# A change to a kernel

A Trainium2 kernel in raw Bass for eight cores. Each change is traced through the code before it is run; then its result is given, and at the end why.

## The inputs

From the reference program:

~~~python
kernel_name = 'mk_prb_d1_jaxref_r8_a3f553'
~~~

The reference program's inputs, by name, type and shape, before any split over the cores:

~~~text
L0_attn_hidden_states: float32 [2, 2048, 128]
L0_attn_Wqkv: float32 [128, 384]
L0_attn_bqkv: float32 [384]
L0_attn_Wout: float32 [128, 128]
L0_attn_bout: float32 [128]
L0_ffn_Wqkv: float32 [6, 128, 3072]
L0_ffn_q_scale: float32 [6, 64]
L0_ffn_k_scale: float32 [6, 64]
L0_ffn_Wo: float32 [6, 1024, 128]
L0_ffn_ln_g: float32 [6, 128]
L0_ffn_ln_b: float32 [6, 128]
L0_ffn_W1: float32 [6, 128, 682]
L0_ffn_b1: float32 [6, 682]
L0_ffn_W2: float32 [6, 341, 128]
L0_ffn_b2: float32 [6, 128]
~~~

## The kernel

This version passes the check below. Parts that the changes do not touch are left out, as marked.

~~~python
import math
from collections import namedtuple
from contextlib import ExitStack
import numpy as np
import concourse.bass as bass
from concourse import mybir
P = 128
BATCH, SEQ, D = 2, 2048, 128
DEPTH, HEADS, DH = 6, 16, 64
INNER = HEADS * DH
WIN = 32
WINS = P // WIN
HALF = DH // 2
# ... lines 14 to 16 left out
FROWS = [P, P, FF - 2 * P]
NH, NDH, NM = 16, 8, 64
NL = SEQ // NM
PINV_ITERS = 6
PAIRS = NH // 2
EPS = 1e-5
CORES = 8
PER_BATCH = CORES // BATCH
REACH = 2 + WIN
SLAB_TILES = 5
SLAB = SLAB_TILES * P
HALO_TILES = 1
LOCAL = HALO_TILES + SLAB_TILES
OWN = -(-(SEQ - SLAB) // (PER_BATCH - 1))
assert OWN + REACH * (DEPTH - 1) <= SLAB
ENDS = [min(SLAB + i * OWN, SEQ) for i in range(PER_BATCH)]
BT = SEQ // P
LN_TILES = BT + LOCAL
CHUNK = 4 * P
CHUNKS = SEQ // CHUNK
UH = HEADS // 2
UW = UH * DH
# ... lines 39 to 43 left out
C_ROT = 0
C_IDENT = C_ROT + 4 * LOCAL * DH
C_DECAY = C_IDENT + P
C_EARLIER = C_DECAY + 1
C_HEAD = C_EARLIER + 1
C_PAIR = C_HEAD + NH
C_MASK = C_PAIR + 2 * NDH
# ... lines 51 to 62 left out
def constants(core):
    first = core % PER_BATCH == 0
# ... lines 65 to 92 left out
def after(eng, sem, n):
    if n >= 0:
        eng.wait_ge(sem, n + 1)
def run_steps(step, n_units, lag, unit, lead=0):
# ... lines 97 to 101 left out
def plain_unit(g):
    return Unit(g, 0, g, g % 2, 0, g)
def final_unit(layer):
    return 2 * (FIRST[layer + 1] if layer + 1 < DEPTH else N_TILES) - 1 if layer >= 0 else -1
def program(nc, hid, slab, a_wqkv, a_bqkv, a_wout, a_bout, wqkv, q_scale, k_scale, wo, ln_g, ln_b, w1, b1, w2, b2,
            const, out):
    fp32, bf16 = mybir.dt.float32, mybir.dt.bfloat16
    part = mybir.dt.float32r
    ALU, ACT, AX = mybir.AluOpType, mybir.ActivationFunctionType, mybir.AxisListType
    ctx = ExitStack()
    with ctx:
        def sb(name, shape, dt=fp32, scope=ctx):
            return scope.enter_context(nc.sbuf_tensor(name, shape, dt))
        def sem(name):
            return ctx.enter_context(nc.semaphore(name))
        psum = ctx.enter_context(nc.psum_tensor("psum", [P, 8 * 512], fp32))
        bank = [psum[:, i * 512:(i + 1) * 512] for i in range(8)]
        xa = sb("xa", [P, LOCAL * P + 1])
        att = sb("att", [P, SLAB_TILES, D])
        consts = sb("consts", [P, C_MASK])
        rot = consts[:, C_ROT:C_IDENT].rearrange("p (k t d) -> p k t d", k=4, t=LOCAL)
        ident = consts[:, C_IDENT:C_IDENT + P]
        decay = consts[:, C_DECAY:C_DECAY + 1]
        earlier = consts[:, C_EARLIER:C_EARLIER + 1]
        identb = sb("identb", [P, P], bf16)
        mask = sb("mask", [P, 2, UW], bf16)
# ... lines 128 to 134 stand in the diff
        stage = sb("stage", [P, STAGES, PIECE])
        wqkv_hi, wqkv_lo = sb("wqkv_hi", [P, 2, 3 * INNER], part), sb("wqkv_lo", [P, 2, 3 * INNER], part)
        w1_sb = sb("w1_sb", [P, 2, 2 * FF])
        w2_sb = sb("w2_sb", [P, 2, FK, D])
# ... lines 139 to 154 left out
        def make_table(layer, k):
            for hf in range(2):
                dst, src = slice(hf * HALF, (hf + 1) * HALF), (hf + k) % 2
# ... lines 158 to 161 left out
        qTa = sb("qTa", [P, SLAB])
        klb = sb("klb", [P, NH, NM])
# ... lines 164 to 167 left out
        awout = sb("awout", [P, D])
        with ExitStack() as ny:
            xb = sb("xb", [P, SEQ], scope=ny)
            xq = sb("xq", [P, SLAB], scope=ny)
            xl = sb("xl", [P, NM], scope=ny)
            a_land, a_in = sem("a_land"), sem("a_in")
# ... lines 174 to 185 stand in the diff
            a_bias, a_lp, a_ql, a_klo = (sem(n) for n in ("a_bias", "a_lp", "a_ql", "a_klo"))
            a_k_mm, a_kT, a_v_mm, a_vT, a_vtr, a_v = (sem(n) for n in ("a_k_mm", "a_kT", "a_v_mm", "a_vT", "a_vtr", "a_v"))
            a_q, a_qT = sem("a_q"), sem("a_qT")
            Q_PARTS = [slice(i, min(i + CHUNK, SLAB)) for i in range(0, SLAB, CHUNK)]
            with ExitStack() as scope:
                xtok = sb("xtok", [P, LN_TILES, D], scope=scope)
# ... lines 192 to 217 stand in the diff
                        for k in range(FK):
                            for at, off in ((B_VAL, 0), (B_GATE, FF)):
# ... lines 220 to 225 left out
                        with nc.allow_non_contiguous_dma(reason="a few per-feature parameters"):
                            for dst, src in loads:
                                sp.dma_start(dst, src).then_inc(p_in, 16)
                        for i in range(STAGES):
                            load_wqkv(sp, 0, i)
# ... lines 231 to 251 stand in the diff
                        def moments(n):
                            first, end = BATCHES[n]
                            b, done = slice(first, end), STATS * n + end
                            for k in range(first, end):
                                nc.vector.bn_stats(stats[:, k, :], xtok[:, k, :]).then_inc(s_stat, 1)
                            dve.wait_ge(s_stat, done)
                            nc.vector.tensor_tensor(mean[:, b], stats[:, b, 1], stats[:, b, 4], ALU.add).then_inc(s_stat, 1)
                            nc.vector.tensor_tensor(diff[:, b], stats[:, b, 1], stats[:, b, 4], ALU.subtract).then_inc(s_stat, 1)
                            nc.vector.tensor_tensor(var[:, b], stats[:, b, 2], stats[:, b, 5], ALU.add).then_inc(s_stat, 1)
                            dve.wait_ge(s_stat, done + 3)
                            nc.vector.tensor_scalar(mean[:, b], mean[:, b], 0.5, None, ALU.mult).then_inc(s_stat, 1)
                            nc.vector.tensor_tensor(diff[:, b], diff[:, b], diff[:, b], ALU.mult).then_inc(s_stat, 1)
                            nc.vector.tensor_scalar(var[:, b], var[:, b], 1.0 / D, EPS, ALU.mult, ALU.add).then_inc(s_stat, 1)
# ... lines 265 to 273 stand in the diff
                            nc.vector.scalar_tensor_tensor(out=sq[:, b], in0=sq[:, b], scalar=-0.5, in1=var[:, b], op0=ALU.mult,
                                                           op1=ALU.mult).then_inc(s_newton, 1)
                            dve.wait_ge(s_newton, 3 * n + 2)
# ... lines 277 to 322 stand in the diff
                            act.wait_ge(s_ln, 2 * n + 1)
                            nc.scalar.activation(small[:, 4, b], small[:, 3, b], ACT.Exp, scale=-0.5).then_inc(s_ln, 1)
                        def put(n):
                            first, count = GROUPS[n]
                            after(act, s_tr, n)
                            src = bank[n % 2][:, 0:count * P]
                            if first < BT:
                                nc.scalar.copy(xb[:, first * P:(first + count) * P], src).then_inc(s_put, 1)
                                return
                            at = (first - BT) * P
                            nc.scalar.copy(xa[rows(0), at:at + count * P], src[rows(0), :])
                            nc.scalar.copy(xa[rows(1), at + 1:at + 1 + count * P], src[rows(1), :])
# ... lines 335 to 425 stand in the diff
                    n = k // 2
# ... lines 427 to 452 stand in the diff
                                .then_inc(r_max, 1)
                        def row_copy(c):
                            after(dve, n_tr, c)
                            nc.vector.tensor_copy(nT[:, c % 2, :], z_bank(c)[:, 2 * P:4 * P]).then_inc(n_row, 1)
# ... lines 457 to 460 left out
                        def landmarks_max():
# ... lines 462 to 465 left out
                            nc.vector.tensor_tensor(e2[:, :, :], s2, m2[:, :].unsqueeze(2).broadcast_to([P, PAIRS, NM]),
                                                    ALU.subtract).then_inc(c_x, 1)
                        def landmarks_norm():
                            dve.wait_ge(c_x, 4)
                            nc.vector.tensor_reduce(d2[:, :], e2[:, :, :], AX.X, ALU.add).then_inc(c_x, 1)
                            dve.wait_ge(c_x, 5)
                            nc.vector.reciprocal(m2[:, :], d2[:, :]).then_inc(c_x, 1)
# ... lines 473 to 491 stand in the diff
                                landmarks_norm()
                            if h == 2:
                                nc.vector.tensor_reduce(pick[:, :, :], ident.rearrange("p (g a c) -> p a c g", g=4, a=2), AX.X, ALU.add)\
# ... lines 495 to 499 left out
                    def _(act):
                        def exponent(h):
# ... lines 502 to 504 left out
                            nc.scalar.activation(eT[:, h % 2, :, :], psum[:, b * 512:(b + 2) * 512].rearrange("p (i k) -> p i k", i=2), ACT.Exp)\
                                .then_inc(t_e, 1)
# ... lines 507 to 512 stand in the diff
                                act.wait_ge(c_x, 3)
                                nc.scalar.activation(e2[:, :, :], e2[:, :, :], ACT.Exp).then_inc(c_x, 1)
# ... lines 515 to 518 left out
                    def _(pe):
                        def by_rows(k, n):
                            c, s, g = unit_of(k)
                            r, p = slice(32 * g, 32 * g + 32), 2 * g + s
                            if n == 0:
                                after(pe, r_max, k - 2 if k >= 8 else k - 6)
                            q, kk = (qlb_hi, kT_hi) if n == 0 else (qlb_hi, kT_lo) if n == 1 else (qlb_lo, kT_hi)
                            return nc.tensor.matmul(row_bank(k)[:, :], q[r, 2 * p:2 * p + 2, :].rearrange("p h m -> p (h m)"),
                                                    kk[r, c * CHUNK:(c + 1) * CHUNK], start=(n == 0), stop=(n == 2))
# ... lines 528 to 540 left out
                        def products(h):
                            c, half = h // 4, h % 2
                            after(pe, t_e, h)
                            for a in range(2):
                                t = 4 * c + 2 * (h % 4 // 2) + a
                                for i in range(2):
                                    for s in range(2):
                                        n = 2 * i + s
                                        last = nc.tensor.matmul(
                                            z_bank(c)[32 * n:32 * n + 32, half * P:(half + 1) * P], vt[:, t, 4 * half + n, :],
                                            eT[:, h % 2, i, a * 2 * P + s * P:a * 2 * P + (s + 1) * P],
                                            start=False, stop=True, skip_group_check=True)
                            last.then_inc(t_z, 1)
# ... lines 554 to 559 stand in the diff
                                nc.tensor.matmul(z_bank(c)[:, (2 + s) * P:(3 + s) * P], nmz[:, c, s, :], identb[:, :], start=True, stop=True)
                            nc.tensor.matmul(z_bank(c)[:, 0:2 * P], zero[:, :], nmz[:, c, :, :].rearrange("p s c -> p (s c)"),
                                             start=True, stop=True).then_inc(n_tr, 1)
                        def z_turn(c):
                            after(pe, z_c, c)
# ... lines 565 to 583 stand in the diff
                            for n in range(7):
                                for i in range(2):
# ... lines 586 to 596 stand in the diff
                                products(h - 1)
# ... lines 598 to 601 left out
            with ExitStack() as inner:
# ... lines 603 to 607 left out
                with nc.Block() as block:
# ... lines 609 to 653 left out
                    def _(pool):
                        for i in range(PIECES):
                            c = slice(i * PIECE, (i + 1) * PIECE)
                            pool.wait_ge(w_in[i % STAGES], 16 * (i // STAGES + 1))
                            nc.gpsimd.tensor_copy(wqkv_hi[:, 0, c], stage[:, i % STAGES, :]).then_inc(w_high, 1)
# ... lines 659 to 664 stand in the diff
                            nc.gpsimd.tensor_scalar(wout2[:, a, :], awout[:, :], parity[:, a:a + 1], None, ALU.mult)
# ... lines 666 to 722 left out
        with ExitStack() as scope:
# ... lines 724 to 743 left out
            xn = buf("xn", [P, P])
# ... lines 745 to 792 left out
            with nc.Block() as block:
# ... lines 794 to 882 left out
                    def step(at):
                        run(q_normal, at(1))
                        run(k_sine, at(1))
                        run(k_normal, at(1))
                        run(low_and_tables, at(0))
                        run(q_sine, at(0))
                        run(x_low, first_half(at(-1)))
                        run(p_normal, at(2))
# ... lines 891 to 996 left out
                    def step(at):
                        run(gelu, tile(at(8)))
                        run(w_high_part, at(0))
                        run(k_halo, at(1))
                        run(q_square, at(0))
                        run(exponent, at(2))
                        run(k_square, at(0))
                        run(x_high, first_half(at(-1)))
                        run(q_copy, at(1))
                        run(xn_copy, tile(at(7)))
                        run(p_copy, at(3))
                        run(k_copy, at(1))
                        run(ffn_root, tile(at(6)))
                        run(o_copy, at(4))
                        run(qk_root, at(0))
                        run(v_copy, at(0))
# ... lines 1013 to 1043 left out
                    def maximum(u):
                        after(dve, s_mm, u.g)
                        after(dve, sub_done, u.g - 2)
                        nc.vector.tensor_reduce(sm[:, u.half, :], s_view, AX.X, ALU.max).then_inc(max_done, 1)
# ... lines 1048 to 1178 left out
                    def step(at):
                        run(maximum, at(2))
                        run(hidden, tile(at(8)))
                        run(ffn_moments, tile(at(6)))
                        run(ffn_aggregate, tile(at(6)))
                        run(subtract, at(2))
                        run(ffn_normal, tile(at(7)))
                        run(ffn_variance, tile(at(6)))
                        run(ffn_add, tile(at(8)))
                        run(q_rotate, at(0))
                        run(squares, at(0))
                        run(denominators, at(2))
                        run(attention_add, tile(at(5)))
                        run(reciprocals, at(2))
                        run(guard, at(0))
                        run(k_rotate, at(0))
                        newton(at(0), tile(at(6)))
# ... lines 1196 to 1212 left out
                def _(pe):
# ... lines 1214 to 1253 left out
                    def value(u):
                        pe.wait_ge(w1_in[u.layer % 2], 16 * (u.layer // 2 + 1))
                        after(pe, f2_xT, u.n)
                        after(pe, oT_ready, min(u.g + 3, N_UNITS - 1))
                        up(u, bO, 0, f2_val)
# ... lines 1259 to 1338 left out
                    def own_scores(t):
                        after(pe, v_raw, N_UNITS - 1)
# ... lines 1341 to 1348 stand in the diff
                        after(pe, sub_done, N_UNITS - 1)
                        after(pe, d_add, t - 1)
# ... lines 1351 to 1369 left out
                    def step(at):
                        run(k_turn, at(2))
                        run(v_project, at(1))
                        run(gate, tile(at(8)))
                        run(scores, at(2))
                        run(value, tile(at(8)))
                        run(x_turn, tile(at(6)))
                        run(k_project, at(0))
                        run(q_project, at(0))
                        run(ffn_out, tile(at(8)))
                        run(p_turn, at(3))
                        run(xn_turn, tile(at(7)))
                        run(q_turn, at(1))
                        run(weighted, at(4))
                        run(project_out, at(5))
# ... lines 1385 to 1409 left out
shared["L0_ffn_Wo"].reshape(DEPTH, HEADS // 2, P, D).transpose(0, 2, 1, 3))
    in_maps = []
    for core in range(CORES):
        batch, end = x[core // PER_BATCH], ENDS[core % PER_BATCH]
        start = end - SLAB - HALO_TILES * P
        before = np.zeros((max(-start, 0), D), x.dtype)
        slab = np.concatenate([before, batch[max(start, 0):end]])
# ... lines 1417 to 1424 left out
    for core in range(CORES):
# ... lines 1426 to 1429 left out
~~~

## The check

Each version is built for the chip and then run in the instruction-level simulator with its race detector on. The run must end, and the outputs must be finite and agree with the reference within bounds. A version can fail by a data race, a semaphore race, a deadlock, NaN or inf, wrong values, a read of memory that it has not written, or a refusal by the build. The simulator fills memory that was never written with NaN and refuses most reads of bytes that still belong to an earlier tile. The race detector takes semaphore waits and drains, with what follows from them, as order. Queue order serves between TensorE's matmuls and transposes, except in the row-tile case below; on another engine it does not order a compute instruction's write after an earlier compute instruction's read, whatever the distance. It also counts as data races, when nothing orders them, two engines on one PSUM bank and 32-partition quadrant, reads included; two matmuls from different row tiles of one tiling mode into one bank and quadrant; and two Pool instructions in which different Q7 cores both read or both write the same 16 partitions, the cores being counted from each operand's start partition. A wait on an engine's compute instruction covers its earlier compute instructions. Most reads of SBUF or PSUM bytes last written under another tensor's name are refused, padding included.

## Change 1, to the kernel above

~~~diff
--- before.py
+++ after.py
@@ -128,7 +128,7 @@
         scales = sb("scales", [P, 2, DEPTH, DH])
         par = sb("par", [P, DEPTH, B_ALL])
         par_halo = sb("par_halo", [P, 1])
-        x_in, c_in, m_in, p_in, s_init = sem("x_in"), sem("c_in"), sem("m_in"), sem("p_in"), sem("s_init")
+        x_in, c_in, m_in, p_in, r_in, s_init = (sem(n) for n in ("x_in", "c_in", "m_in", "p_in", "r_in", "s_init"))
         s_stat, s_ln, s_norm, s_tr, s_put, f_par = (sem(n) for n in ("s_stat", "s_ln", "s_norm", "s_tr", "s_put", "f_par"))
         def rows(h):
             return slice(64 * h, 64 * h + 64)
@@ -174,12 +174,17 @@
             aw = sb("aw", [P, 3 * D], scope=ny)
             ab = sb("ab", [P, 3], scope=ny)
             about = sb("about", [P, D], scope=ny)
-            kT = sb("kT_a", [P, 2, CHUNK], scope=ny)
+            mask32 = sb("mask32", [P, 2 * UW], scope=ny)
+            o_in, x_att = sem("o_in"), sem("x_att")
             kT_hi, kT_lo = sb("kT_hi", [P, SEQ], part, scope=ny), sb("kT_lo", [P, SEQ], part, scope=ny)
             vt = sb("vt_a", [P, BT, PAIRS, 32], scope=ny)
             vTc = sb("vTc", [P, 2, CHUNK], scope=ny)
             ql, kl = sb("ql", [P, NM], scope=ny), sb("kl", [P, NM], scope=ny)
-            qlb = sb("qlb", [P, NH, NM], scope=ny)
+            ql_hi, ql_lo, kl_hi, kl_lo = (sb(n, [P, NM], part, scope=ny) for n in ("ql_hi", "ql_lo", "kl_hi", "kl_lo"))
+            heads = consts[:, C_HEAD:C_HEAD + NH].unsqueeze(2).broadcast_to([P, NH, NM])
+            NLC = CHUNK // NL
+            ones, zero = sb("ones", [P, P], bf16, scope=ny), sb("zero", [P, P], bf16, scope=ny)
+            nmz = sb("nmz", [P, CHUNKS, 2, P], bf16, scope=ny)
             qlb_hi, qlb_lo = sb("qlb_hi", [P, NH, NM], part, scope=ny), sb("qlb_lo", [P, NH, NM], part, scope=ny)
             zb = sb("zb", [P, PAIRS, 2 * NDH], scope=ny)
             qscale = 1.0 / math.sqrt(NDH)
@@ -192,26 +197,27 @@
                 stats = sb("stats0", [P, LN_TILES, 6], scope=scope)
                 small = sb("small0", [P, 6, LN_TILES], scope=scope)
                 xn = sb("xn0", [P, 2, 4, D], scope=scope)
-                mask32 = sb("mask32", [P, 2 * UW], scope=scope)
                 GROUPS = [(4 * i, 4) for i in range(CHUNKS)] + [(BT, 4), (BT + 4, LOCAL - 4)]
-                BATCHES = [(0, 8), (8, LN_TILES)]
+                BATCHES = [(0, 4), (4, BT), (BT, LN_TILES)]
                 STATS = 7
-                x_first, x_zero, s_newton = sem("x_first"), sem("x_zero"), sem("s_newton")
+                x_first, x_slab, x_zero, s_newton = sem("x_first"), sem("x_slab"), sem("x_zero"), sem("s_newton")
+                a_split, s_slab = sem("a_split"), sem("s_slab")
                 with nc.Block() as block:
                     @block.sync
                     def _(sp):
                         src = hid.rearrange("(n p) d -> p n d", p=P)
-                        sp.dma_start(xtok[:, 0:8, :], src[:, 0:8, :]).then_inc(x_first, 16)
-                        sp.dma_start(xtok[:, 8:BT, :], src[:, 8:BT, :]).then_inc(x_in, 16)
-                        sp.dma_start(xtok[:, BT:, :], slab.rearrange("(n p) d -> p n d", p=P)).then_inc(x_in, 16)
-                        sp.dma_start(consts[:, :], const[:, 0:C_MASK]).then_inc(c_in, 16)
-                        sp.dma_start(mask32[:, :], const[:, C_MASK:]).then_inc(m_in, 16)
+                        sp.dma_start(xtok[:, 0:4, :], src[:, 0:4, :]).then_inc(x_first, 16)
+                        sp.dma_start(consts[:, C_IDENT:], const[:, C_IDENT:C_MASK]).then_inc(c_in, 16)
                         sp.dma_start(aw[:, :], a_wqkv).then_inc(a_in, 16)
                         with nc.allow_non_contiguous_dma(reason="a few per-feature parameters"):
                             sp.dma_start(ab[:, :], a_bqkv.rearrange("(k p) -> p k", p=P)).then_inc(a_in, 16)
-                        sp.dma_start(awout[:, :], a_wout).then_inc(a_in, 16)
-                        sp.dma_start(about[:, :], a_bout.partition_broadcast(P)).then_inc(a_in, 16)
-                        sp.wait_ge(c_in, 16)
+                        sp.dma_start(xtok[:, 4:BT, :], src[:, 4:BT, :]).then_inc(x_in, 16)
+                        sp.dma_start(xtok[:, BT:, :], slab.rearrange("(n p) d -> p n d", p=P)).then_inc(x_slab, 16)
+                        sp.dma_start(mask32[:, :], const[:, C_MASK:]).then_inc(m_in, 16)
+                        sp.dma_start(awout[:, :], a_wout).then_inc(o_in, 16)
+                        sp.dma_start(about[:, :], a_bout.partition_broadcast(P)).then_inc(o_in, 16)
+                        sp.dma_start(att[:, :, :], slab[HALO_TILES * P:, :].rearrange("(n p) d -> p n d", p=P)).then_inc(x_att, 16)
+                        sp.dma_start(consts[:, 0:C_IDENT], const[:, 0:C_IDENT]).then_inc(r_in, 16)
                         loads = []
                         for k, src in ((0, q_scale), (1, k_scale)):
                             loads.append((scales[:, k, :, :], src.partition_broadcast(P)))
@@ -231,21 +237,27 @@
                         load_w1(sp, 0)
                         load_wo(sp, 0)
                         load_w2(sp, 0)
-                        sp.wait_ge(a_in, 64)
                     @block.gpsimd
                     def _(pool):
                         nc.gpsimd.memset(xa[64:P, 0:1], 0.0).then_inc(x_zero, 1)
                         pool.wait_ge(x_zero, 1)
                         nc.gpsimd.memset(par[:, :, :], 0.0).then_inc(f_par, 1)
+                        nc.gpsimd.memset(zero[:, :], 0.0)
+                        nc.gpsimd.memset(nmz[:, :, :, :], 0.0).then_inc(s_init, 1)
+                        nc.gpsimd.memset(ones[:, :], 1.0)
                         nc.gpsimd.memset(vt[:, :, :, 2 * NDH:], 1.0)
-                        for n in range(CHUNKS):
-                            after(pool, a_kT, n)
-                            c = slice(n * CHUNK, (n + 1) * CHUNK)
-                            nc.gpsimd.tensor_tensor(kT_lo[:, c], kT[:, n % 2, :], kT_hi[:, c], ALU.subtract).then_inc(a_klo, 1)
-                        pool.wait_ge(a_in, 64)
-                        pool.wait_ge(s_init, 3)
-                        nc.gpsimd.tensor_tensor(att[:, :, :], att[:, :, :], about[:, :].unsqueeze(1).broadcast_to([P, SLAB_TILES, D]),
-                                                ALU.add).then_inc(a_bias, 1)
+                        pool.wait_ge(c_in, 16)
+                        nc.gpsimd.tensor_copy(identb[:, :], ident)
+                        pool.wait_ge(s_newton, 3 * len(BATCHES))
+                        for g in (4, 5):
+                            at, count = GROUPS[g]
+                            after(pool, s_tr, g - 2)
+                            for t in range(at, at + count):
+                                last = nc.gpsimd.tensor_scalar(xn[:, g % 2, t - at, :], xtok[:, t, :], small[:, 0, t:t + 1], small[:, 4, t:t + 1],
+                                                               ALU.subtract, ALU.mult)
+                            last.then_inc(s_slab, 1)
+                        pool.wait_ge(a_split, 2)
+                        nc.gpsimd.tensor_tensor(qlb_lo[:, :, :], ql_lo[:, :].unsqueeze(1).broadcast_to([P, NH, NM]), heads, ALU.mult)
                     @block.vector
                     def _(dve):
                         mean, var, diff, r, sq = (small[:, k, :] for k in (0, 1, 2, 4, 5))
@@ -265,9 +277,8 @@
                             dve.wait_ge(s_stat, done + 6)
                             nc.vector.scalar_tensor_tensor(out=var[:, b], in0=diff[:, b], scalar=0.25, in1=var[:, b], op0=ALU.mult,
                                                            op1=ALU.add).then_inc(s_stat, 1)
-                        def normalise(n):
-                            first, end = BATCHES[n]
-                            b = slice(first, end)
+                        def deviations(n):
+                            b = slice(*BATCHES[n])
                             dve.wait_ge(s_ln, 2 * (n + 1))
                             nc.vector.tensor_tensor(sq[:, b], r[:, b], r[:, b], ALU.mult).then_inc(s_newton, 1)
                             dve.wait_ge(s_newton, 3 * n + 1)
@@ -277,46 +288,65 @@
                             nc.vector.scalar_tensor_tensor(out=r[:, b], in0=sq[:, b], scalar=1.5, in1=r[:, b], op0=ALU.add,
                                                            op1=ALU.mult).then_inc(s_newton, 1)
                             dve.wait_ge(s_newton, 3 * n + 3)
-                            for g, (at, count) in enumerate(GROUPS):
-                                if not first <= at < end:
-                                    continue
-                                after(dve, s_tr, g - 2)
-                                for j in range(count):
-                                    t = at + j
-                                    last = nc.vector.tensor_scalar(xn[:, g % 2, j, :], xtok[:, t, :], mean[:, t:t + 1],
-                                                                   r[:, t:t + 1], ALU.subtract, ALU.mult)
-                                last.then_inc(s_norm, 1)
+                        def normalise(g):
+                            at, count = GROUPS[g]
+                            after(dve, s_tr, g - 2)
+                            for t in range(at, at + count):
+                                last = nc.vector.tensor_scalar(xn[:, g % 2, t - at, :], xtok[:, t, :], mean[:, t:t + 1],
+                                                               r[:, t:t + 1], ALU.subtract, ALU.mult)
+                            last.then_inc(s_norm, 1)
+                        def k_rest(n):
+                            after(dve, a_kT, n)
+                            c = slice(n * CHUNK, (n + 1) * CHUNK)
+                            nc.vector.scalar_tensor_tensor(out=kT_lo[:, c], in0=bank[2 + n % 2][:, :], scalar=ab[:, 1:2], in1=kT_hi[:, c],
+                                                           op0=ALU.add, op1=ALU.subtract).then_inc(a_klo, 1)
+                        def land(n):
+                            after(dve, s_put, n)
+                            m = slice(n * NM // CHUNKS, (n + 1) * NM // CHUNKS)
+                            nc.vector.tensor_reduce(xl[:, m], xb[:, n * CHUNK:(n + 1) * CHUNK].rearrange("p (m l) -> p m l", l=NL), AX.X, ALU.add)\
+                                .then_inc(a_land, 1)
                         dve.wait_ge(x_first, 16)
                         moments(0)
-                        dve.wait_ge(x_in, 32)
+                        deviations(0)
+                        normalise(0)
+                        dve.wait_ge(a_in, 32)
+                        nc.vector.tensor_scalar(ab[:, 0:1], ab[:, 0:1], qscale, None, ALU.mult).then_inc(a_ql, 1)
+                        dve.wait_ge(x_in, 16)
                         moments(1)
-                        normalise(0)
+                        deviations(1)
                         normalise(1)
-                        dve.wait_ge(s_put, CHUNKS)
-                        nc.vector.tensor_reduce(xl[:, :], xb[:, :].rearrange("p (m l) -> p m l", l=NL), AX.X, ALU.add).then_inc(a_land, 1)
-                        dve.wait_ge(c_in, 16)
-                        nc.vector.tensor_copy(identb[:, :], ident).then_inc(s_init, 1)
-                        dve.wait_ge(m_in, 16)
-                        nc.vector.tensor_copy(mask[:, :, :].rearrange("p a b -> p (a b)"), mask32[:, :]).then_inc(s_init, 1)
-                        nc.vector.tensor_copy(att[:, :, :], xtok[:, BT + HALO_TILES:, :]).then_inc(s_init, 1)
-                        dve.wait_ge(a_in, 64)
-                        nc.vector.tensor_scalar(ab[:, 0:1], ab[:, 0:1], qscale, None, ALU.mult).then_inc(a_land, 1)
-                        dve.wait_ge(a_land, 2)
+                        dve.wait_ge(x_slab, 16)
+                        moments(2)
+                        k_rest(0)
+                        land(0)
+                        normalise(2)
+                        deviations(2)
+                        k_rest(1)
+                        normalise(3)
+                        land(1)
+                        k_rest(2)
+                        land(2)
+                        land(3)
+                        dve.wait_ge(a_lp, 1)
+                        dve.wait_ge(a_ql, 1)
+                        nc.vector.tensor_scalar(ql[:, :], bank[2][:, 0:NM], qscale / NL, ab[:, 0:1], ALU.mult, ALU.add).then_inc(a_ql, 1)
+                        dve.wait_ge(a_ql, 2)
+                        nc.vector.tensor_copy(ql_hi[:, :], ql[:, :]).then_inc(a_split, 1)
+                        dve.wait_ge(a_split, 1)
+                        nc.vector.tensor_tensor(ql_lo[:, :], ql[:, :], ql_hi[:, :], ALU.subtract).then_inc(a_split, 1)
+                        nc.vector.tensor_tensor(qlb_hi[:, :, :], ql_hi[:, :].unsqueeze(1).broadcast_to([P, NH, NM]), heads, ALU.mult)
+                        k_rest(3)
                         dve.wait_ge(a_lp, 2)
-                        nc.vector.tensor_scalar(ql[:, :], bank[2][:, 0:NM], qscale / NL, ab[:, 0:1], ALU.mult, ALU.add).then_inc(a_ql, 1)
                         nc.vector.tensor_scalar(kl[:, :], bank[4][:, 0:NM], 1.0 / NL, ab[:, 1:2], ALU.mult, ALU.add).then_inc(a_ql, 1)
-                        dve.wait_ge(a_ql, 2)
-                        heads = consts[:, C_HEAD:C_HEAD + NH].unsqueeze(2).broadcast_to([P, NH, NM])
-                        nc.vector.tensor_tensor(qlb[:, :, :], ql[:, :].unsqueeze(1).broadcast_to([P, NH, NM]), heads, ALU.mult)\
-                            .then_inc(a_ql, 1)
                         dve.wait_ge(a_ql, 3)
-                        nc.vector.tensor_copy(qlb_hi[:, :, :], qlb[:, :, :]).then_inc(a_ql, 1)
-                        dve.wait_ge(a_ql, 4)
-                        nc.vector.tensor_tensor(qlb_lo[:, :, :], qlb[:, :, :], qlb_hi[:, :, :], ALU.subtract).then_inc(a_ql, 1)
+                        nc.vector.tensor_copy(kl_hi[:, :], kl[:, :]).then_inc(a_split, 1)
+                        dve.wait_ge(a_split, 3)
+                        nc.vector.tensor_tensor(kl_lo[:, :], kl[:, :], kl_hi[:, :], ALU.subtract)
                     @block.scalar
                     def _(act):
                         nc.scalar.preload_act_table_set("natural_log_exp_and_others")
-                        for n, (first, end) in enumerate(BATCHES):
+                        def roots(n):
+                            first, end = BATCHES[n]
                             b = slice(first, end)
                             act.wait_ge(s_stat, end + STATS * (n + 1))
                             nc.scalar.activation(small[:, 3, b], small[:, 1, b], ACT.Ln).then_inc(s_ln, 1)
@@ -335,91 +365,111 @@
                             skip = HALO_TILES * P if at == 0 else 0
                             q_at = at + skip - HALO_TILES * P
                             nc.scalar.copy(xq[:, q_at:q_at + count * P - skip], src[:, skip:]).then_inc(s_put, 1)
-                        act.wait_ge(a_in, 64)
-                        def step(at):
-                            u = at(0)
-                            if u:
-                                after(act, a_k_mm, u.g)
-                                after(act, a_klo, u.g - 2)
-                                nc.scalar.activation(kT[:, u.slot, :], bank[2 + u.slot][:, :], ACT.Identity, bias=ab[:, 1:2])
-                                nc.scalar.activation(kT_hi[:, u.n * CHUNK:(u.n + 1) * CHUNK], bank[2 + u.slot][:, :], ACT.Identity,
-                                                     bias=ab[:, 1:2]).then_inc(a_kT, 1)
-                                after(act, a_v_mm, u.g)
-                                after(act, a_vtr, u.g - 2)
-                                nc.scalar.activation(vTc[:, u.slot, :], bank[4 + u.slot][:, :], ACT.Identity,
-                                                     bias=ab[:, 2:3]).then_inc(a_vT, 1)
-                            u = at(1)
-                            if u:
-                                after(act, a_vtr, u.g)
-                                nc.scalar.copy(vt[:, u.n * 4:u.n * 4 + 4, :, 0:2 * NDH],
-                                               bank[6 + u.slot][:, :].rearrange("p (a n d) -> p a n d", a=4, n=PAIRS))\
-                                    .then_inc(a_v, 1)
-                        for n in range(len(GROUPS)):
-                            put(n)
-                            step(lambda k: plain_unit(n - 1 - k) if 0 <= n - 1 - k < CHUNKS else None)
-                        act.wait_ge(a_land, 2)
-                        for k, c in enumerate(Q_PARTS):
-                            after(act, a_q, k)
-                            nc.scalar.activation(qTa[:, c], bank[k][:, 0:c.stop - c.start], ACT.Identity, scale=qscale, bias=ab[:, 0:1])\
-                                .then_inc(a_qT, 1)
+                        def key(n):
+                            after(act, a_k_mm, n)
+                            nc.scalar.activation(kT_hi[:, n * CHUNK:(n + 1) * CHUNK], bank[2 + n % 2][:, :], ACT.Identity,
+                                                 bias=ab[:, 1:2]).then_inc(a_kT, 1)
+                        def value(n):
+                            after(act, a_v_mm, n)
+                            after(act, a_vtr, n - 2)
+                            nc.scalar.activation(vTc[:, n % 2, :], bank[4 + n % 2][:, :], ACT.Identity, bias=ab[:, 2:3]).then_inc(a_vT, 1)
+                        def value_rows(n):
+                            after(act, a_vtr, n)
+                            nc.scalar.copy(vt[:, n * 4:n * 4 + 4, :, 0:2 * NDH],
+                                           bank[6][:, :].rearrange("p (a n d) -> p a n d", a=4, n=PAIRS)).then_inc(a_v, 1)
+                        roots(0)
+                        put(0)
+                        act.wait_ge(a_in, 32)
+                        roots(1)
+                        key(0)
+                        value(0)
+                        put(1)
+                        roots(2)
+                        value_rows(0)
+                        key(1)
+                        value(1)
+                        put(2)
+                        value_rows(1)
+                        key(2)
+                        value(2)
+                        put(3)
+                        value_rows(2)
+                        key(3)
+                        value(3)
+                        put(4)
+                        value_rows(3)
+                        put(5)
                     @block.tensor
                     def _(pe):
-                        pe.wait_ge(c_in, 16)
-                        def step(at):
-                            u = at(0)
-                            if u:
-                                x = xb[:, u.n * CHUNK:(u.n + 1) * CHUNK]
-                                after(pe, s_put, u.n)
-                                after(pe, a_kT, u.g - 2)
-                                nc.tensor.matmul(bank[2 + u.slot][:, :], aw[:, D:2 * D], x, start=True, stop=True).then_inc(a_k_mm, 1)
-                                after(pe, a_vT, u.g - 2)
-                                nc.tensor.matmul(bank[4 + u.slot][:, :], aw[:, 2 * D:3 * D], x, start=True, stop=True).then_inc(a_v_mm, 1)
-                            u = at(1)
-                            if u:
-                                after(pe, a_vT, u.g)
-                                after(pe, a_v, u.g - 2)
-                                for j in range(4):
-                                    last = nc.tensor.transpose(bank[6 + u.slot][:, j * P:(j + 1) * P], vTc[:, u.slot, j * P:(j + 1) * P], ident)
-                                last.then_inc(a_vtr, 1)
-                        for n, (first, count) in enumerate(GROUPS):
-                            after(pe, s_norm, n)
+                        def turn(n):
+                            first, count = GROUPS[n]
+                            if n < CHUNKS:
+                                after(pe, s_norm, n)
+                            else:
+                                after(pe, s_slab, n - CHUNKS)
                             after(pe, s_put, n - 2)
                             for j in range(count):
                                 last = nc.tensor.transpose(bank[n % 2][:, j * P:(j + 1) * P], xn[:, n % 2, j, :], ident)
                             last.then_inc(s_tr, 1)
-                            if n == 1:
-                                pe.wait_ge(a_in, 64)
-                            if n == len(GROUPS) - 1:
-                                pe.wait_ge(a_land, 1)
-                                after(pe, a_kT, CHUNKS - 2)
-                                after(pe, a_vT, CHUNKS - 2)
-                                for k in range(2):
-                                    nc.tensor.matmul(bank[2 + 2 * k][:, 0:NM], aw[:, k * D:(k + 1) * D], xl[:, :], start=True, stop=True)\
-                                        .then_inc(a_lp, 1)
-                            step(lambda k: plain_unit(n - 1 - k) if 0 <= n - 1 - k < CHUNKS else None)
-                        pe.wait_ge(s_put, len(GROUPS))
-                        for k, c in enumerate(Q_PARTS):
-                            nc.tensor.matmul(bank[k][:, 0:c.stop - c.start], aw[:, 0:D], xq[:, c], start=True, stop=True).then_inc(a_q, 1)
+                        def key(n):
+                            after(pe, s_put, n)
+                            after(pe, a_klo, n - 2)
+                            nc.tensor.matmul(bank[2 + n % 2][:, :], aw[:, D:2 * D], xb[:, n * CHUNK:(n + 1) * CHUNK], start=True, stop=True)\
+                                .then_inc(a_k_mm, 1)
+                        def value(n):
+                            after(pe, a_vT, n - 2)
+                            nc.tensor.matmul(bank[4 + n % 2][:, :], aw[:, 2 * D:3 * D], xb[:, n * CHUNK:(n + 1) * CHUNK], start=True, stop=True)\
+                                .then_inc(a_v_mm, 1)
+                        def value_turn(n):
+                            after(pe, a_vT, n)
+                            after(pe, a_v, n - 1)
+                            for j in range(4):
+                                last = nc.tensor.transpose(bank[6][:, j * P:(j + 1) * P], vTc[:, n % 2, j * P:(j + 1) * P], ident)
+                            last.then_inc(a_vtr, 1)
+                        def landmarks(k):
+                            pe.wait_ge(a_land, CHUNKS)
+                            after(pe, a_klo if k == 0 else a_vT, CHUNKS - 2)
+                            nc.tensor.matmul(bank[2 + 2 * k][:, 0:NM], aw[:, k * D:(k + 1) * D], xl[:, :], start=True, stop=True).then_inc(a_lp, 1)
+                        pe.wait_ge(c_in, 16)
+                        turn(0)
+                        pe.wait_ge(a_in, 32)
+                        key(0)
+                        value(0)
+                        turn(1)
+                        value_turn(0)
+                        key(1)
+                        value(1)
+                        turn(2)
+                        value_turn(1)
+                        key(2)
+                        value(2)
+                        turn(3)
+                        value_turn(2)
+                        key(3)
+                        value(3)
+                        turn(4)
+                        landmarks(0)
+                        landmarks(1)
+                        turn(5)
+                        value_turn(3)
             GR, PER = 4, PAIRS // 4
             x2 = sb("x2", [P, GR, PER, NM], scope=ny)
             e2 = sb("e2", [P, PAIRS, NM], scope=ny)
             m2, d2 = sb("m2", [P, PAIRS], scope=ny), sb("d2", [P, PAIRS], scope=ny)
             idc = sb("idc", [P, 3, NM], scope=ny)
             c_s, c_x = sem("c_s"), sem("c_x")
-            nmz = sb("nmz", [P, CHUNKS, 2, P], bf16, scope=ny)
             negative = nmz[:, :, :, :].rearrange("p c s (g z) -> p g s c z", z=32)[:, :, :, :, 0]
             zall = sb("zall", [P, CHUNKS, PAIRS, 32], scope=ny)
             zm, rz, fz = sb("zm", [P, PAIRS], scope=ny), sb("rz", [P, PAIRS], scope=ny), sb("fz", [P, CHUNKS, PAIRS], scope=ny)
             zsum = sb("zsum", [P, PAIRS, 2 * NDH + 1], scope=ny)
             z_w, z_f, z_done = sem("z_w"), sem("z_f"), sem("z_done")
             with ExitStack() as inner:
-                ones, zero = sb("ones", [P, P], bf16, scope=inner), sb("zero", [P, P], bf16, scope=inner)
                 nT = sb("nT", [P, 2, 2 * P], bf16, scope=inner)
                 eT = sb("eT", [P, 2, 2, CHUNK], scope=inner)
                 zs = sb("zs", [P, 2 * P], scope=inner)
                 pick = sb("pick", [P, 2, 2 * NDH], scope=inner)
                 b_pick, b_parity = sem("b_pick"), sem("b_parity")
-                r_s, r_max, n_zero, n_tr, n_row = (sem(n) for n in ("r_s", "r_max", "n_zero", "n_tr", "n_row"))
+                r_s, r_max, n_tr, n_row = (sem(n) for n in ("r_s", "r_max", "n_tr", "n_row"))
                 t_s, t_e, t_z, z_c, z_tr, z_s = (sem(n) for n in ("t_s", "t_e", "t_z", "z_c", "z_tr", "z_s"))
                 ROUNDS = 4 * CHUNKS
                 def unit_of(k):
@@ -427,26 +477,36 @@
                     return n // 4, n % 4 // 2, 2 * (n % 2) + k % 2
                 def row_bank(k):
                     return bank[(0, 1, 3, 4, 5, 6)[k]] if k < 6 else bank[k % 2]
+                def row_banks(q):
+                    b = (0, 3, 5)[q] if q < 3 else 0
+                    return psum[:, b * 512:(b + 2) * 512].rearrange("p (i k) -> p i k", i=2)
                 def z_bank(c):
                     return bank[2 if c % 2 else 7]
                 with nc.Block() as block:
                     @block.gpsimd
                     def _(pool):
-                        nc.gpsimd.memset(nmz[:, :, :, :], 0.0)
-                        nc.gpsimd.memset(zero[:, :], 0.0)
-                        nc.gpsimd.memset(ones[:, :], 1.0).then_inc(n_zero, 1)
-                        pool.wait_ge(n_zero, 1)
                         for k, v in enumerate((7.0, 15.0, 13.0)):
                             for h in range(2):
                                 last = nc.gpsimd.tensor_scalar(idc[rows(h), k, :], ident[rows(h), rows(h)], v, None, ALU.mult)
                         last.then_inc(c_x, 1)
                         pool.wait_ge(c_x, 1)
+                        pool.wait_ge(m_in, 16)
+                        nc.gpsimd.tensor_copy(mask[:, :, :].rearrange("p a b -> p (a b)"), mask32[:, :])
+                        pool.wait_ge(o_in, 32)
+                        pool.wait_ge(x_att, 16)
+                        nc.gpsimd.tensor_tensor(att[:, :, :], att[:, :, :], about[:, :].unsqueeze(1).broadcast_to([P, SLAB_TILES, D]),
+                                                ALU.add).then_inc(a_bias, 1)
                         nc.gpsimd.tensor_tensor(klb[:, :, :], kl[:, :].unsqueeze(1).broadcast_to([P, NH, NM]),
                                                 consts[:, C_HEAD:C_HEAD + NH].unsqueeze(2).broadcast_to([P, NH, NM]), ALU.mult)
                     @block.vector
                     def _(dve):
                         s2 = bank[2][:, 0:PAIRS * NM].rearrange("p (n m) -> p n m", m=NM)
-                        def maximum(k):
+                        def maximum(q):
+                            c, s, g = unit_of(2 * q)
+                            after(dve, r_s, 2 * q + 1)
+                            nc.vector.tensor_reduce(nmz[:, c, s, :].rearrange("p (g z) -> p g z", z=32)[:, g:g + 2, 0], row_banks(q), AX.X,
+                                                    ALU.max, negate=True).then_inc(r_max, 2)
+                        def row_maximum(k):
                             c, s, g = unit_of(k)
                             after(dve, r_s, k)
                             nc.vector.tensor_reduce(nmz[:, c, s, 32 * g:32 * g + 1], row_bank(k)[:, :], AX.X, ALU.max, negate=True)\
@@ -473,19 +533,19 @@
                             dve.wait_ge(c_x, 6)
                             nc.vector.tensor_tensor(x2[:, :, :, :].rearrange("p g j c -> p (g j) c"), e2[:, :, :],
                                                     m2[:, :].unsqueeze(2).broadcast_to([P, PAIRS, NM]), ALU.mult).then_inc(c_x, 1)
-                        dve.wait_ge(n_zero, 1)
-                        for k in range(8):
-                            maximum(k)
+                        for q in range(4):
+                            maximum(q)
                         row_copy(0)
-                        maximum(8)
-                        maximum(9)
+                        row_maximum(8)
+                        row_maximum(9)
                         landmarks_max()
                         for h in range(ROUNDS):
+                            if h + 5 < ROUNDS:
+                                row_maximum(2 * h + 10)
                             if h % 4 == 3 and h // 4 + 1 < CHUNKS:
                                 row_copy(h // 4 + 1)
-                            for k in (2 * h + 10, 2 * h + 11):
-                                if k < 2 * ROUNDS:
-                                    maximum(k)
+                            if h + 5 < ROUNDS:
+                                row_maximum(2 * h + 11)
                             if h % 4 == 0 and h >= 4:
                                 z_copy(h // 4 - 1)
                             if h == 1:
@@ -507,6 +567,10 @@
                         def z_store(c):
                             after(act, z_tr, c)
                             nc.scalar.copy(zall[:, c, :, :], z_bank(c)[:, 2 * P:4 * P].rearrange("p (n d) -> p n d", d=32)).then_inc(z_s, 1)
+                        for k, c in enumerate(Q_PARTS):
+                            after(act, a_q, k)
+                            nc.scalar.activation(qTa[:, c], bank[7 if k == 0 else 2][:, 0:c.stop - c.start], ACT.Identity, scale=qscale,
+                                                 bias=ab[:, 0:1]).then_inc(a_qT, 1)
                         for h in range(ROUNDS):
                             exponent(h)
                             if h == 0:
@@ -554,6 +618,8 @@
                         def rows_turn(c):
                             after(pe, r_max, 8 * c + 7)
                             after(pe, z_s, c - 2)
+                            if c == 0:
+                                pe.wait_ge(a_qT, 1)
                             if c == 1:
                                 pe.wait_ge(c_x, 3)
                             for s in range(2):
@@ -565,19 +631,28 @@
                             for half in range(2):
                                 last = nc.tensor.transpose(z_bank(c)[:, (2 + half) * P:(3 + half) * P], zs[:, half * P:(half + 1) * P], ident)
                             last.then_inc(z_tr, 1)
+                        def slab_queries():
+                            for k, c in enumerate(Q_PARTS):
+                                nc.tensor.matmul(bank[7 if k == 0 else 2][:, 0:c.stop - c.start], aw[:, 0:D], xq[:, c], start=True, stop=True)\
+                                    .then_inc(a_q, 1)
                         def landmark_scores():
+                            pe.wait_ge(a_qT, 2)
                             for n in range(PAIRS):
-                                last = nc.tensor.matmul(bank[2][:, n * NM:(n + 1) * NM],
-                                                        qlb[:, 2 * n:2 * n + 2, :].rearrange("p h m -> p (h m)"), kl[:, :], start=True, stop=True)
+                                q_hi, q_lo = (q[:, 2 * n:2 * n + 2, :].rearrange("p h m -> p (h m)") for q in (qlb_hi, qlb_lo))
+                                o = bank[2][:, n * NM:(n + 1) * NM]
+                                nc.tensor.matmul(o, q_hi, kl_hi[:, :], start=True, stop=False)
+                                nc.tensor.matmul(o, q_hi, kl_lo[:, :], start=False, stop=False)
+                                last = nc.tensor.matmul(o, q_lo, kl_hi[:, :], start=False, stop=True)
                             last.then_inc(c_s, 1)
-                        pe.wait_ge(n_zero, 1)
-                        for q in range(5):
+                        for first, end in ((0, 4), (4, 8), (8, 10)):
                             for n in range(3):
-                                for i in range(2):
-                                    last = by_rows(2 * q + i, n)
+                                for k in range(first, end):
+                                    last = by_rows(k, n)
                                     if n == 2:
                                         last.then_inc(r_s, 1)
-                            if q == 2:
+                            if first == 0:
+                                slab_queries()
+                            if first == 4:
                                 landmark_scores()
                         rows_turn(0)
                         for h in range(ROUNDS):
@@ -586,11 +661,10 @@
                                     last = by_keys(h, i, n)
                                 if n == 6:
                                     last.then_inc(t_s, 1)
-                                if n in (0, 1, 3) and h + 5 < ROUNDS:
-                                    for i in range(2):
-                                        last = by_rows(2 * h + 10 + i, (0, 1, 3).index(n))
-                                        if n == 3:
-                                            last.then_inc(r_s, 1)
+                                if n < 6 and h + 5 < ROUNDS:
+                                    last = by_rows(2 * h + 10 + n // 3, n % 3)
+                                    if n % 3 == 2:
+                                        last.then_inc(r_s, 1)
                             if h % 4 == 3 and h // 4 + 1 < CHUNKS:
                                 rows_turn(h // 4 + 1)
                             if h:
@@ -659,6 +733,7 @@
                             pool.wait_ge(w_high, i + 1)
                             nc.gpsimd.tensor_tensor(wqkv_lo[:, 0, c], stage[:, i % STAGES, :], wqkv_hi[:, 0, c], ALU.subtract).then_inc(w_low, 1)
                         pool.wait_ge(p_in, 16 * N_LOADS)
+                        pool.wait_ge(r_in, 16)
                         for k in range(4):
                             make_table(0, k)
                         for a in range(2):
@@ -1341,8 +1416,8 @@
                         after(pe, k_used, N_UNITS - 1)
                         after(pe, d_sub, t - 1)
                         for c in range(2):
-                            last = nc.tensor.matmul(bA[c][:, :], qTa[:, t * P:(t + 1) * P],
-                                                    klb[:, c * UH:(c + 1) * UH, :].rearrange("p h m -> p (h m)"), start=True, stop=True)
+                            last = nc.tensor.matmul(bA[c][:, :], qTa[rows(c), t * P:(t + 1) * P],
+                                                    klb[rows(c), c * UH:(c + 1) * UH, :].rearrange("p h m -> p (h m)"), start=True, stop=True)
                         last.then_inc(d_s, 1)
                     def own_turn(t):
                         after(pe, kb_ready, N_UNITS - 1)
~~~

### Trace

**Step 1. The hunks.**
1. Semaphore `r_in` is added.
2. In `ny`, `kT` and `qlb` go. `mask32`, `ql_hi/lo`, `kl_hi/lo`, `ones`, `zero`, `nmz`, `o_in`, `x_att` and `heads` come.
3. SP loads: `consts` is split in two, `att` gets its own DMA, and each group gets its own semaphore.
4. Pool, block 1: memsets, `identb`, slab normalising for groups 4 and 5, `qlb_lo`.
5. DVE, block 1: three batches, `k_rest`, `land`, splits of `ql` and `kl`.
6. ACT and PE, block 1: hand-ordered lists; banks 0/1 turns, 2/3 keys, 4/5 values, 6 value turns.
7. Block 2: paired `maximum(q)`, queries in banks 7 and 2, three-part landmark scores, a new row order.
8. Block 3: Pool waits on `r_in`.
9. Tail: `own_scores` contracts 64 rows.

**Step 2. Loads.** `a_in` now counts two DMAs and every wait is 32. `o_in` has two and the wait is 32. `x_first`, `x_in`, `x_slab`, `c_in`, `m_in`, `x_att` and `r_in` have one each, awaited at 16. No wait stands at a partial sum of shared DMAs, which is the hazard the Trainium skill's DMA page describes. `mask32` and `about` live in `ny`, so their block 2 reads find them. `att` has 640 rows from `slab[128:]`, five tiles. The rotary columns `0:C_IDENT` are first awaited before `make_table(0, k)`; other readers in block 3, if any, are left out.

Does DVE read `heads` without a `c_in` wait? It has passed `dve.wait_ge(a_lp, 1)`, which PE raises after its own `pe.wait_ge(c_in, 16)`. The order follows. Pool waits on `c_in` itself.

**Step 3. Statistics counts.** `LN_TILES` is 22. Batch 0: 4 + 7 = 11. Batch 1: `done` = 7 + 16 = 23, and 11 + 12 = 23; it ends at 30. Batch 2: `done` = 14 + 22 = 36, and 30 + 6 = 36; it ends at 43. `roots` waits for 11, 30, 43. `s_ln` goes 2, 4, 6 and `s_newton` 3, 6, 9. Pool waits for 9, so `mean`, `r` and the slab tiles (through DVE's `x_slab` wait) are ordered.

**Step 4. `xn` slots and banks 0/1.** `normalise(2)` waits `s_tr` ≥ 1 and `normalise(3)` ≥ 2. Pool's g = 4 waits ≥ 3 and g = 5 ≥ 4, so slot 0 is rewritten only after turn 2 read it. Turns 4 and 5 wait `s_slab` 1 and 2. Turn 5 waits `s_put` ≥ 4, which means put 3 has emptied bank 1. The slots hold.

**Step 5. Banks 2 to 6.** ACT's `key(n)` and DVE's `k_rest(n)` both read bank 2 + n%2. `k_rest` waits `a_kT`, so the two reads do not overlap, and PE's `key(n)` waits `a_klo` n-2. `landmarks(0)` overwrites bank 2 after `a_klo` ≥ 3, which covers chunk 2. `landmarks(1)` takes bank 4 after `a_vT` ≥ 3. Bank 6 is single: `value_turn(n)` waits `a_v` n-1. `k_rest` has one PSUM tensor, one SBUF tensor and a pointer scalar, which is legal.

**Step 6. Deadlock in block 1?** Turn 0, put 0, key 0 and value 0 run. `roots(1)` needs `moments(1)`, which DVE reaches after `normalise(0)`. `roots(2)` follows put 1, and `moments(2)` precedes `k_rest(0)`, so 43 arrives. `deviations(2)` needs `s_ln` 6 after that. Middle: PE `key(2)` needs `s_put` ≥ 3 and `a_klo` ≥ 1, both ahead. End: turn 4 needs Pool's first slab group; the landmarks need `land(3)`, hence put 3. Turn 5 needs put 3 only, so `value_turn(3)` runs before ACT's `value_rows(3)` and put 5. DVE's `k_rest(3)` needs ACT `key(3)`, which does not wait on the landmarks. The lists drain.

**Step 7. Landmark split.** `a_ql` goes 1 (bias), 2 (`ql`), 3 (`kl`). `a_split` goes 1, 2, 3. `qlb_hi` reads `ql_hi` after 1, Pool reads `ql_lo` after 2, `kl_lo` reads after 3. `qlb_hi`, `qlb_lo` and `kl_lo` raise nothing; is their reader ordered? They are read in block 2 only. The end of a block also carried the unsignalled `klb` write to PE in the printed old code, and it separates these writes from their reads. No DVE write here lands on bytes read earlier without a wait between.

**Step 8. Pool cores.** `xa[64:P]` is followed by the `x_zero` wait. The other block 1 operands start at partition 0. In block 2 `idc[rows(1)]` starts at 64; the block boundary lies before it and `pool.wait_ge(c_x, 1)` after it. That closes.

**Step 9. Paired maxima.** q = 0, 1, 2, 3 reads banks 0/1, 3/4, 5/6, 0/1, matching k = 0..7. Output columns are g and g+1 with g = 2(q%2). Each pair waits `r_s` ≥ 2q+2 and adds 2. PE k = 6 waits `r_max` ≥ 1 and k = 7 ≥ 2, both met by q = 0. k = 8 and 9 wait 7 and 8, met by q = 3. Bank 0 passes from row group 0 (k = 0) to row group 2 (k = 6) only through that wait, so different row tiles never meet there unordered.

**Step 10. Rounds.** Round 0: `by_rows(10, 0)` waits `r_max` ≥ 9, given by `row_maximum(8)`. Round 3: `row_maximum(16)` goes, then `row_copy(1)` needs `rows_turn(1)`, which needs `r_max` ≥ 16, reached by k = 15 in round 2. PE passes `by_rows(17)` with that same 16. Round 10 issues k = 30 and 31; `rows_turn(3)` in round 11 needs 32, which arrives. No cycle.

**Step 11. Banks 7 and 2 in block 2.** Queries go to bank 7 (512 columns) and bank 2 (128). `landmark_scores` waits `a_qT` ≥ 2; `rows_turn(0)` on bank 7 waits ≥ 1; `rows_turn(1)` on bank 2 waits `c_x` 3. ACT issues the two activations first, so nothing circles. Each landmark group is start, middle, stop before the next start in the bank. The PSUM page says a start clears bits, not data, so finished columns survive.

**Step 12. `own_scores`.** Head h owns eight partitions, so heads 8c to 8c+7 lie in `rows(c)` provided the left-out `C_HEAD` contents are that indicator; the dropped products are then zeros. Both operands start at 64c. The two row tiles write different banks `bA[0]` and `bA[1]`, and the next t waits `d_sub`. No conflict arises.

**Step 13. Space.** Block 1 loses about 4.5 KiB (`kT`, `qlb`, against `nmz`, `ones`, `zero` and the splits); block 2 loses about 3 KiB. Neither block comes nearer its SBUF limit.

**Step 14. Weighing.** No fault was found. The riskiest new access is DVE's read of banks 2/3 in `k_rest` beside ACT and PE. `after(dve, a_kT, n)` closes one side and `after(pe, a_klo, n - 2)` the other. What remains is unseen: waits on old counts in left-out lines and early readers of `rot`. The forecast is a pass.

Verdict before the run: it passes the check (chance of passing: 83 in 100).

### Result

The version passed the check. It also gave the right result on a Trainium2 chip.

## Why change 1 passed

A near version failed with a data race:

~~~text
RaceCondition: Serialization hazard (Pool instruction with Q7 core 0 reading SBUF partitions 64-79 then Pool instruction with Q7 core 4 reading SBUF partitions 64-79): the earlier instruction is Pool instruction #25 and engine Pool is only synchronized with Pool instructions through #19 when the current instruction issues; two Q7 cores both reading, or both writing, the same 16 SBUF partitions at the same time can corrupt data and hang the Pool engine (seen on trn2 hardware). Make the Pool engine wait for the earlier instruction's completion before it issues the current one.
Earlier instruction:
[cut]
~~~

From that version to this one:

~~~diff
--- before.py
+++ after.py
@@ -490,4 +490,5 @@
                                 last = nc.gpsimd.tensor_scalar(idc[rows(h), k, :], ident[rows(h), rows(h)], v, None, ALU.mult)
                         last.then_inc(c_x, 1)
+                        pool.wait_ge(c_x, 1)
                         pool.wait_ge(m_in, 16)
                         nc.gpsimd.tensor_copy(mask[:, :, :].rearrange("p a b -> p (a b)"), mask32[:, :])
~~~

The riskiest spot is Pool's second block. The loop computes `idc[rows(h), k, :]` from `ident[rows(h), rows(h)]`, and its last trip has h = 1, so the operands start at partition 64. Counted from the operand's start, core 0 then reads partitions 64-79. This change puts `nc.gpsimd.tensor_copy(mask[:, :, :]...` after the loop. It starts at partition 0, so core 4 reads 64-79. That is one group of 16 partitions read by two different cores.

The deciding rule comes from the message and the stated check: two Pool instructions in which different Q7 cores both read, or both write, the same 16 partitions must be ordered by a wait or a drain, or what follows from them. `last.then_inc(c_x, 1)` with `pool.wait_ge(c_x, 1)` supplies it, and a wait on the last instruction covers the earlier ones.

The near version differs by exactly that wait and fails with core 0 then core 4 on SBUF partitions 64-79. Pool instruction #25 is likely the last of the six `idc` instructions, and #19 the last before them. The remaining `pool.wait_ge(m_in, 16)` waits on a DMA and says nothing about Pool.

Within the loop, both halves use cores 0-3 on disjoint partitions, so no pair arises there. The version passed the simulator and, separately, a Trainium2 chip.

The trace in hindsight. The forecast was right. Step 8 decided it: it named `idc[rows(1)]` starting at 64 and `pool.wait_ge(c_x, 1)` after it, though without spelling out the core pair. Step 14 ranked `k_rest` as riskiest instead; its two waits do hold.

Step 6 is false in "Turn 5 needs put 3 only": `turn(5)` also waits for `s_slab` ≥ 2, as step 4 had it. Pool's group 5 needs `s_tr` ≥ 4, which turn 3 gives, so no cycle follows.

The result settles the doubts about old counts and early readers of `rot` for this version. Step 12 rested on the left-out contents of `C_HEAD`, and step 7 on what the end of a block orders.

To carry over. When a Pool instruction is placed after one whose operands start at another partition, recount which Q7 core takes each 16 partitions in both. If two different cores read, or both write, the same group, look for a wait that covers the earlier instruction's completion, or a drain, between them; a wait on an unrelated DMA does not serve.
